# A change to a kernel

A Trainium2 kernel in raw Bass. Each change is traced through the code before it is run; then its result is given, and at the end why.

## The inputs

From the reference program:

~~~python
kernel_name = 'mk_xattn_seq_d4_seqx_r8_d173a5'
~~~

The reference program's inputs, by name, type and shape:

~~~text
x: float32 [4, 256, 256]
ctx_2048: float32 [4, 256, 256]
mask_BxS2_bf1: bool [4, 256]
mask_Bx1xSxS2_ff0: float32 [4, 1, 256, 256]
L0_xattn_Wq: float32 [256, 256]
L0_xattn_Wk: float32 [256, 256]
L0_xattn_Wv: float32 [256, 256]
L0_xattn_Wo: float32 [256, 256]
L0_xattn_ln_gamma: float32 [256]
L0_xattn_ln_beta: float32 [256]
L0_xattn_gate: float32 [1]
L1_xattn_ln1_w: float32 [256]
L1_xattn_ln1_b: float32 [256]
L1_xattn_ln2_w: float32 [256]
L1_xattn_ln2_b: float32 [256]
L1_xattn_maa_x: float32 [256]
L1_xattn_maa_w: float32 [256]
L1_xattn_maa_k: float32 [256]
L1_xattn_maa_v: float32 [256]
L1_xattn_maa_r: float32 [256]
L1_xattn_maa_g: float32 [256]
L1_xattn_maa_w1: float32 [256, 160]
L1_xattn_maa_w2: float32 [5, 32, 256]
L1_xattn_time_decay: float32 [256]
L1_xattn_decay_w1: float32 [256, 64]
L1_xattn_decay_w2: float32 [64, 256]
L1_xattn_faaaa: float32 [32, 8, 1]
L1_xattn_Wr: float32 [256, 256]
L1_xattn_Wk: float32 [256, 256]
L1_xattn_Wv: float32 [256, 256]
L1_xattn_Wg: float32 [256, 256]
L1_xattn_Wo: float32 [256, 256]
L1_xattn_gn_w: float32 [256]
L1_xattn_gn_b: float32 [256]
L1_xattn_fmaa_k: float32 [256]
L1_xattn_fmaa_r: float32 [256]
L1_xattn_fWk: float32 [256, 256]
L1_xattn_fWr: float32 [256, 256]
L1_xattn_fWv: float32 [256, 256]
L2_xattn_Wq: float32 [256, 256]
L2_xattn_bq: float32 [256]
L2_xattn_Wk: float32 [256, 64]
L2_xattn_bk: float32 [64]
L2_xattn_Wv: float32 [256, 64]
L2_xattn_bv: float32 [64]
L2_xattn_Wo: float32 [256, 256]
L2_xattn_bo: float32 [256]
L2_xattn_gamma: float32 [256]
L2_xattn_beta: float32 [256]
L3_xattn_ln1_scale: float32 [256]
L3_xattn_ln1_offset: float32 [256]
L3_xattn_wq1: float32 [256, 2048]
L3_xattn_bq1: float32 [2048]
L3_xattn_wk1: float32 [256, 2048]
L3_xattn_bk1: float32 [2048]
L3_xattn_wv1: float32 [256, 2048]
L3_xattn_bv1: float32 [2048]
L3_xattn_wo1: float32 [2048, 256]
L3_xattn_bo1: float32 [256]
L3_xattn_bias_k1: float32 [1, 1, 16, 128]
L3_xattn_bias_v1: float32 [1, 1, 16, 128]
L3_xattn_ln2_scale: float32 [256]
L3_xattn_ln2_offset: float32 [256]
L3_xattn_wq2: float32 [256, 2048]
L3_xattn_bq2: float32 [2048]
L3_xattn_wk2: float32 [256, 2048]
L3_xattn_bk2: float32 [2048]
L3_xattn_wv2: float32 [256, 2048]
L3_xattn_bv2: float32 [2048]
L3_xattn_wo2: float32 [2048, 256]
L3_xattn_bo2: float32 [256]
L3_xattn_bias_k2: float32 [1, 1, 16, 128]
L3_xattn_bias_v2: float32 [1, 1, 16, 128]
L3_xattn_ln_mlp_scale: float32 [256]
L3_xattn_ln_mlp_offset: float32 [256]
L3_xattn_w_fc1: float32 [256, 1024]
L3_xattn_b_fc1: float32 [1024]
L3_xattn_w_fc2: float32 [1024, 256]
L3_xattn_b_fc2: float32 [256]
~~~

## The kernel

This version passes the check below. Parts that the changes do not touch are left out, as marked.

~~~python
from contextlib import ExitStack
import numpy as np
import concourse.bass as bass
from concourse import mybir
ALU = mybir.AluOpType
ACT = mybir.ActivationFunctionType
AX_X = mybir.AxisListType.X
F32 = mybir.dt.float32
BF16 = mybir.dt.bfloat16
U8 = mybir.dt.uint8
P = 128
B, S, C = 4, 256, 256
N = B * S
TQ = S // P
KC = C // P
# ... lines 16 to 20 left out
HEADS1, DIM1, MIX, DMIX, DDEC = 32, 8, 5, 32, 64
# ... lines 22 to 25 left out
BF16_ONES = float(np.array([0x3f803f80], np.uint32).view(np.float32)[0])
# ... lines 27 to 36 left out
class Chain:
    def __init__(self, eng, sem):
        self.eng, self.sem, self.n = eng, sem, 0
    def link(self, ins):
        self.n += 1
        ins.then_inc(self.sem, 1)
        self.eng.wait_ge(self.sem, self.n)
def build(nc, d, out):
    with ExitStack() as ctx:
        def sb(name, shape, dt=F32):
            return ctx.enter_context(nc.sbuf_tensor(name, shape, dt))
# ... lines 48 to 50 left out
            return ctx.enter_context(nc.semaphore(name))
        J0, J1, S0, S1 = (bank(n) for n in ("J0", "J1", "S0", "S1"))
        TT, OO = (ctx.enter_context(nc.psum_tensor(n, [P, 1024], F32)) for n in ("TT", "OO"))
        T0, T1, O0, O1 = TT[:, 0:512], TT[:, 512:1024], OO[:, 0:512], OO[:, 512:1024]
# ... lines 55 to 61 stand in the diff
        ctxT = sb("ctxT", [P, KC, N])
        weights_a = sb("weights_a", [P, 4 * 4096 + HEADS3])
        early = sb("early", [P, 4 * 4096 + HEADS3])
        km0 = sb("km0", [P, 16 * S])
# ... lines 66 to 84 left out
        WEIGHTS = ["L0_q", "L0_k", "L0_v", "L0_o", "L1_r", "L1_k", "L1_v", "L1_g", "L1_o", "L1_fk", "L1_fr",
# ... lines 86 to 165 left out
        QK = sb("QK", [P, 2, 2, 260])
# ... lines 167 to 196 left out
        def take_variance(dve, chain, eps, rstd, var_ready):
# ... lines 198 to 200 left out
            dve.tensor_scalar(rstd[:, :, :], moments[:, :, 1:2], eps, None, ALU.add).then_inc(var_ready, 1)
# ... lines 202 to 214 left out
        def step(name):
            if name not in steps:
                steps[name] = sem(name)
            return steps[name]
# ... lines 219 to 246 left out
        def project(pe, bank_, weight, moving, n_out, done_sem):
# ... lines 248 to 251 left out
            if done_sem is not None:
                mm.then_inc(done_sem, 1)
        def project_tokens(pe, bank_, src, weight, n, done_sem):
            for t in range(TQ):
                for k in range(KC):
                    mm = pe.matmul(bank_[:, t * S:t * S + n], src[:, k, t * P:(t + 1) * P], weight(k),
                                   start=(k == 0), stop=(k == KC - 1))
            mm.then_inc(done_sem, 1)
# ... lines 260 to 303 left out
        def front_act(layer, act, b, bank_x, bank_a):
# ... lines 305 to 309 left out
            if layer in (0, 2):
                act.activation(hT[:, :, 0:S], two(bank_x), ACT.Copy).then_inc(hT_ready, 1)
# ... lines 312 to 336 left out
        def fetch_q(dve, a, g, h):
            scale = float(DIM3) ** -0.5
            dve.wait_ge(qk_done, g + 1)
            dve.tensor_scalar(QK[:, h % 2, 0, 0:S], J0[:, 0:S], head_cols(f"bq{a + 1}")[:, h:h + 1],
                              scale, ALU.add, ALU.mult).then_inc(q_ready, 1)
        def bias_rows_pool(pool, a):
            pool.memset(dm, 0.0).then_inc(dm_ready, 1)
            pool.wait_ge(dm_ready, 3 * a + 1)
            pool.tensor_tensor(dm[:, 0:HEADS3 * 33 - 32:33], head_cols(f"bias_v{a + 1}"), head_cols(f"bv{a + 1}"),
                               ALU.subtract).then_inc(dm_ready, 1)
# ... lines 347 to 355 left out
        def bias_rows_act(act, a, bank_):
            act.wait_ge(v17_done, a + 1)
            act.activation(v17[a], bank_[:, 0:C], ACT.Copy).then_inc(v17_ready, 1)
# ... lines 359 to 440 left out
        def split0(eng, n, ready, done_sem, turn, step_sem, at):
            eng.wait_ge(ready, turn)
            exact, rest, parts = exact0[n], rest0[n], parts0[n]
            eng.tensor_tensor(rest, exact, parts[:, 0, :], ALU.subtract).then_inc(step_sem, 1)
            eng.wait_ge(step_sem, at + 1)
            eng.tensor_copy(parts[:, 1, :], rest).then_inc(step_sem, 1)
            eng.wait_ge(step_sem, at + 2)
            eng.tensor_tensor(parts[:, 2, :], rest, parts[:, 1, :], ALU.subtract).then_inc(done_sem, 1)
# ... lines 449 to 479 left out
        def stacked_first():
            def pe_program(pe):
# ... lines 482 to 556 left out
                pe.wait_ge(loaded["ident"], 16)
# ... lines 558 to 632 left out
            def act_program(act):
                def fetch_x(b, bank_):
# ... lines 635 to 637 left out
                    act.activation(hT[:, :, 0:S], two(bank_), ACT.Copy).then_inc(h0_ready, 1)
# ... lines 639 to 646 left out
                def fetch_keys(b, bank_):
# ... lines 648 to 652 left out
                    act.activation(parts0["k"][:, 0, :], bank_[:, :], ACT.Copy).then_inc(keys0_ready, 1)
# ... lines 654 to 668 left out
                def fetch_maxima(m):
# ... lines 670 to 672 left out
                    act.activation(max_rows0, O1[0:PARTS * HEADS_AT, 0:S], ACT.Copy).then_inc(max0_rows_ready, 1)
                    act.wait_ge(max0_rows_ready, m + 1)
                    act.dma_start(q_rows0[m % 4][ROWS0:ROWS0 + PARTS, 1, :, :], max_rows0).then_inc(max0_landed, 16)
                def copy_od(n):
# ... lines 677 to 679 left out
                    act.activation(QT[:, :, :], two(J1), ACT.Copy).then_inc(od0_copied, 1)
                def fetch_on(n):
# ... lines 682 to 684 left out
                    act.activation(OT[:, n % 2, :], J0[:, 0:S], ACT.Copy).then_inc(ot0_ready, 1)
# ... lines 686 to 723 left out
            def pool_program(pool):
# ... lines 725 to 739 left out
                def split_maxima(m):
# ... lines 741 to 747 left out
                    for a in range(PARTS - 1):
# ... lines 749 to 753 left out
                        if a == 0:
                            pool.tensor_tensor(max_work0, max_work0, part, ALU.subtract).then_inc(max0_step, 1)
                            pool.wait_ge(max0_step, at + 4)
                    pool.tensor_tensor(max_split0[:, :, 2 * HEADS_AT:], max_work0,
                                       max_split0[:, :, HEADS_AT:2 * HEADS_AT], ALU.subtract).then_inc(max0_split, 1)
# ... lines 759 to 777 left out
            def dve_program(dve):
# ... lines 779 to 816 left out
                def add_out(b):
                    dve.wait_ge(out0_done, b + 1)
                    x_b = x_of(b).rearrange("p t c -> p (t c)")
                    dve.scalar_tensor_tensor(out=x_b, in0=J0[:, :], scalar=gate[:, 1:2], in1=x_b,
                                             op0=ALU.mult, op1=ALU.add).then_inc(x0_added, 1)
# ... lines 822 to 830 left out
                dve.tensor_scalar(mask0, mask_bytes, 1.0, BIG, ALU.subtract, ALU.mult).then_inc(mask_ready, 1)
                dve.tensor_scalar(mask0T, mask_bytesT, 1.0, BIG, ALU.subtract, ALU.mult).then_inc(mask_ready, 1)
                dve.wait_ge(mask_ready, 2)
                dve.tensor_scalar(mask0, mask0, 2.0, None, ALU.mult).then_inc(mask_ready, 1)
                dve.tensor_scalar(mask0T, mask0T, 2.0, None, ALU.mult).then_inc(mask_ready, 1)
# ... lines 836 to 872 left out
        UNITS = B * HEADS3
# ... lines 874 to 878 left out
        def project_ahead(pe, bank_, u):
            a, b, t, quarter, h, pair = unit(u)
# ... lines 881 to 889 left out
        def copy_ahead(act, bank_, u):
# ... lines 891 to 894 left out
            if h is None:
                act.activation(ahead_out[:, u % 2, :], bank_[:, :], ACT.Copy).then_inc(ahead_copied, 1)
# ... lines 897 to 899 left out
        def store_ahead(sp, u):
            a, b, t, quarter, h, pair = unit(u)
# ... lines 902 to 951 left out
        def split_into(pool, exact, parts, rest_, n, at, done_sem):
            pool.tensor_tensor(rest_[0:n, :], exact[0:n, :], parts[0][0:n, :], ALU.subtract).then_inc(split_step, 1)
# ... lines 954 to 1056 left out
        def stacked_attention():
# ... lines 1058 to 1217 left out
            def act_program(act):
# ... lines 1219 to 1229 left out
                def fetch_maxima(m):
# ... lines 1231 to 1233 left out
                    act.activation(max_rows, J0[0:PARTS * SLOTS2, 0:S], ACT.Copy).then_inc(max_rows_ready, 1)
                    act.wait_ge(max_rows_ready, m + 1)
                    act.dma_start(q_rows[m // 2 % 2][72:72 + PARTS, m % 2, :, :], max_rows).then_inc(max_landed, 16)
                def copy_od(n):
# ... lines 1238 to 1240 left out
                    act.activation(QT[:, :, :], two(J1), ACT.Copy).then_inc(od_copied, 1)
                def fetch_on(n, bank_):
# ... lines 1243 to 1245 left out
                    act.activation(OT[:, n % 2, :], bank_[:, 0:S], ACT.Copy).then_inc(ot2_ready, 1)
                def fetch_x2(b):
                    act.wait_ge(x2_flipped, b)
                    act.activation(hT[:, :, 0:S], two(J0), ACT.Copy).then_inc(h2_ready, 1)
# ... lines 1250 to 1277 left out
            def pool_program(pool):
                def split_maxima(m):
# ... lines 1280 to 1284 left out
                    pool.tensor_scalar(max_work, src, -1.0, 0.0, ALU.mult, ALU.add).then_inc(max_work_step, 1)
                    pool.wait_ge(max_work_step, at + 1)
                    for a in range(PARTS - 1):
# ... lines 1288 to 1292 left out
                        if a == 0:
                            pool.tensor_tensor(max_work, max_work, part, ALU.subtract).then_inc(max_work_step, 1)
                            pool.wait_ge(max_work_step, at + 4)
                    pool.tensor_tensor(max_split[:, :, 2 * SLOTS2:], max_work, max_split[:, :, SLOTS2:2 * SLOTS2],
                                       ALU.subtract).then_inc(max_split_ready, 1)
                def add_mask(at):
                    b, kt = at // CHUNKS2 // 2, chunk_order[at % CHUNKS2][0]
                    both = shifted[at % 2].rearrange("p (a n) -> p a n", a=4)
                    pool.wait_ge(copied2, act_halves(2 * at + 1))
                    pool.tensor_tensor(both, both, mask2T[:, b * TQ + kt, :].unsqueeze(1).to_broadcast([P, 4, S]),
                                       ALU.add).then_inc(summed2, 1)
                def scale_out(b):
# ... lines 1305 to 1307 left out
                    pool.tensor_tensor(xn[:, :, :], xn[:, :, :], gamma, ALU.mult).then_inc(gamma_step, 1)
                    pool.wait_ge(gamma_step, b + 1)
                    pool.tensor_tensor(x_of(b), xn[:, :, :], beta, ALU.add).then_inc(scaled2, 1)
# ... lines 1311 to 1345 left out
            def dve_program(dve):
# ... lines 1347 to 1369 left out
                def fetch_values(b):
# ... lines 1371 to 1376 left out
                    for t in range(TQ):
                        for j in range(2):
                            ins = dve.tensor_tensor(v_pad[b % 2][:, t, :, j, 8 * j:8 * j + 8], src[:, t, :, j, :],
                                                    bias[:, :, j, :], ALU.add)
                    ins.then_inc(values2_ready, 1)
                def normalise(n, bank_):
# ... lines 1383 to 1389 left out
                    dve.tensor_tensor(On[:, 0, :].rearrange("p (a j d) -> p a j d", j=2, d=DIM2),
                                      od[:, :, 0:16].rearrange("p a (j d) -> p a j d", j=2),
                                      sums_.unsqueeze(3).to_broadcast([P, 16, 2, DIM2]), ALU.mult)\
                        .then_inc(on2_ready, 1)
                def add_out(b, bank_):
# ... lines 1395 to 1397 left out
                    dve.tensor_tensor(xn[:, :, :], two(bank_), x_of(b), ALU.add).then_inc(x2_added, 1)
                    dve.wait_ge(x2_added, b + 1)
                def add_bias():
                    bo = row("L2_xattn_bo").unsqueeze(1).to_broadcast([P, TQ, C])
                    chain.link(dve.tensor_tensor(xn[:, :, :], xn[:, :, :], bo, ALU.add))
# ... lines 1403 to 1439 left out
                add_out(B - 1, O0)
# ... lines 1441 to 1448 left out
        EACH = UNITS // B
        IN_SCAN = 8
        def rwkv_block():
# ... lines 1452 to 1456 left out
            exp_ready, decay_ready = step("exp_ready"), step("decay_ready")
            k_done, v_done, r_done, g_done = (step(f"rwkv_{n}_done") for n in "kvrg")
            k_ready, v_ready, r_ready, g_ready = (step(f"rwkv_{n}_ready") for n in "kvrg")
# ... lines 1460 to 1465 stand in the diff
            yg_ready, yg_flipped, ygT_ready = step("yg_ready"), step("yg_flipped"), step("ygT_ready")
            out_done, x_ready = step("out_done"), step("x_ready")
            xc_flipped, xc_ready, sxc_ready = step("xc_flipped"), step("xc_ready"), step("sxc_ready")
            xk2_ready, xr2_ready = step("xk2_ready"), step("xr2_ready")
            fk_done, fr_done, relu_ready = step("fk_done"), step("fr_done"), step("relu_ready")
            kk_ready, rr_ready, fv_done = step("kk_ready"), step("rr_ready"), step("fv_done")
# ... lines 1472 to 1477 left out
            def scratch(half, at, n=KC * S):
                return [km0[:, :], km1][half][:, at:at + n]
            def pair(v):
                return v.rearrange("p (a n) -> p a n", a=2)
# ... lines 1482 to 1488 stand in the diff
                return weights_a[:, i * 520:i * 520 + n]
            xcT = pair(late(0, KC * (S + 1)))
            sxc, xk2, xr2, relu, kk, rr, ygT = (pair(late(i)) for i in range(1, 8))
            xc = late(8).rearrange("p (t c) -> p t c", t=TQ)
            start = scratch(1, 3588, KC * DIM1).rearrange("p (a j) -> p a j", a=2)
# ... lines 1494 to 1498 left out
            ruk = pair(PT[:, 1, :])
            v_tok = V
            yv = probs[:, 0, 0:512]
            tmp = probs[:, 1, 0:512]
            yv3, tmp3 = (v.rearrange("p (h j) -> p h j", j=DIM1) for v in (yv, tmp))
# ... lines 1504 to 1506 left out
            mix_banks = [S0, S1, T1, O0, O1]
            gated_w, gated_b = xf[4], xf[0]
            spread_banks = [T0, J1]
            heads_tile = P // DIM1
            select = mask_b[:, :, :].rearrange("p t n -> p (t n)").bitcast(BF16)
            rest = aT[:, :, :].rearrange("p k n -> p (k n)")
            halves_of_on = On[:, :, :].rearrange("p t n -> p (t n)").bitcast(BF16)
            v_parts = [halves_of_on[:, 0:512], halves_of_on[:, 512:1024],
# ... lines 1515 to 1523 left out
            def pe_program(pe):
                pe.wait_ge(loaded["w1"], 16 * 17)
                pe.wait_ge(loaded["ahead"], 16)
                def flip_out():
                    flip(pe, T0, yv.rearrange("p (t c) -> p t c", t=TQ), yg_flipped)
                def project_out(turn):
                    pe.wait_ge(ygT_ready, turn)
                    project_tokens(pe, T0, ygT, lambda k: w["L1_o"][:, k, :], C, out_done)
# ... lines 1532 to 1540 left out
                def project_fr(turn):
                    pe.wait_ge(xr2_ready, turn)
                    pe.wait_ge(g_ready, 1)
                    if turn > 1:
                        pe.wait_ge(rr_ready, turn - 1)
                    project_tokens(pe, O0, xr2, lambda k: w["L1_fr"][:, k, :], C, fr_done)
                def project_fv(turn):
                    pe.wait_ge(kk_ready, turn)
                    project_tokens(pe, T1, kk, lambda k: w["L1_fv"][:, k, :], C, fv_done)
                def main(b, b_before, following, b_next):
                    u0 = b * EACH
                    def ahead_late(n):
                        u = u0 + 1 + IN_SCAN + n
                        if n >= 2:
                            pe.wait_ge(ahead_copied, u - 1)
                        project_ahead(pe, (S0, S1)[n % 2], u)
                    if b == B // 2:
                        pe.wait_ge(loaded["ahead_k1"], 16)
                    project_ahead(pe, O1, u0)
                    if b_before is not None:
# ... lines 1561 to 1568 left out
                    if b_before is not None:
# ... lines 1570 to 1582 left out
                    def spread(j):
                        if j >= 2:
                            pe.wait_ge(kv_ready, j - 1)
                        for n, part in enumerate(v_parts):
                            mm = pe.matmul(spread_banks[j % 2][:, :], select[:, j * P:(j + 1) * P], part,
                                           start=(n == 0), stop=(n == len(v_parts) - 1))
                        mm.then_inc(spread_done, 1)
                    pe.wait_ge(xv_ready, 1)
                    project(pe, J1, lambda k, o: w["L1_v"][:, k, o * P:(o + 1) * P], xf[2], KC, vT_done)
                    if b_before is not None:
                        flip_xc(1)
                    pe.wait_ge(xf_ready, 1)
                    for k in range(KC):
                        mm = pe.matmul(J0[0:DDEC, 0:S], dec1[:, k, :], xf[0][:, k, :], start=(k == 0), stop=(k == KC - 1))
                    mm.then_inc(dec1_done, 1)
                    pe.wait_ge(xf_ready, 2)
                    project(pe, S0, lambda k, o: w["L1_k"][:, k, o * P:(o + 1) * P], xf[1], KC, k_done)
# ... lines 1600 to 1604 left out
                    pe.wait_ge(xf_ready, 3)
                    project(pe, T1, lambda k, o: w["L1_r"][:, k, o * P:(o + 1) * P], xf[3], KC, r_done)
                    if b_before is None:
                        pe.wait_ge(select_ready, 1)
# ... lines 1609 to 1626 stand in the diff
                        if j == 1:
                            pe.wait_ge(ruk_ready, 1)
                            pe.wait_ge(k_ready, 1)
                            for t in range(TQ):
# ... lines 1631 to 1639 stand in the diff
                            if j == 2:
                                project_fr(1)
                            if j == 4:
                                project_fv(1)
                        if j == 5:
                            pe.wait_ge(v_ready, 1)
                            front_pe(following, pe, S1, None)
                        if j == 0:
                            pe.wait_ge(exp_ready, 1)
                        else:
                            pe.wait_ge(ahead_copied, u0 + 1 + j)
# ... lines 1651 to 1662 stand in the diff
                        ahead_late(2)
                        project_out(2)
                        ahead_late(3)
                        ahead_late(4)
                        flip_xc(2)
                        ahead_late(5)
                        project_fk(2)
                        project_fr(2)
# ... lines 1671 to 1677 stand in the diff
                def fetch_out(turn):
                    act.wait_ge(yg_flipped, turn)
                    act.activation(ygT, two(T0), ACT.Copy).then_inc(ygT_ready, 1)
                def fetch_xc(b, turn):
                    if turn > 1:
                        act.wait_ge(xr2_ready, turn - 1)
                    act.activation(xcT[:, :, 0:1], ctxT[:, :, bass.ds(b * S, 1)], ACT.Copy)
# ... lines 1685 to 1689 left out
                def square_relu(turn):
# ... lines 1691 to 1693 left out
                    act.activation(relu, two(T1), ACT.Relu).then_inc(relu_ready, 1)
                    act.wait_ge(relu_ready, turn)
                    act.activation(kk, relu, ACT.Square).then_inc(kk_ready, 1)
                def sigmoid_r(turn):
# ... lines 1698 to 1700 left out
                    act.activation(rr, two(O0), ACT.Sigmoid).then_inc(rr_ready, 1)
                def fetch_fv(turn):
                    act.wait_ge(fv_done, turn)
                    act.wait_ge(kk_ready, turn)
                    act.activation(relu, two(T1), ACT.Copy).then_inc(fv_read, 1)
                def main(b, b_before, following, b_next):
                    u0 = b * EACH
                    def late(n):
                        copy_ahead(act, (S0, S1)[n % 2], u0 + 1 + IN_SCAN + n)
                    copy_ahead(act, O1, u0)
                    if b_before is not None:
                        fetch_out(1)
                    act.wait_ge(lora_done, 1)
                    act.activation(lora, J0[:, 0:S], ACT.Tanh)
# ... lines 1715 to 1720 stand in the diff
                    act.activation(v_parts[1], rest, ACT.Copy).then_inc(split, 1)
                    if b_before is not None:
                        fetch_xc(b_before, 1)
                    act.wait_ge(k_done, 1)
                    act.activation(kT, two(S0), ACT.Copy).then_inc(k_ready, 1)
                    act.wait_ge(rest_ready, 2)
                    act.activation(v_parts[2], rest, ACT.Copy).then_inc(v_parts_ready, 1)
# ... lines 1728 to 1731 left out
                    ins.then_inc(exp_ready, 1)
                    act.wait_ge(exp_ready, 1)
                    act.activation(wT, wT, ACT.Exp, scale=-1.0).then_inc(decay_ready, 1)
# ... lines 1735 to 1740 stand in the diff
                        act.activation(state[j % 2][:, :, 0:1], start[:, :, j:j + 1], ACT.Copy)\
                            .then_inc(start_ready, 1)
                    first_state(0)
                    first_state(1)
                    act.wait_ge(v_done, 1)
                    act.activation(v_tok[:, :, :], two(S1), ACT.Copy).then_inc(v_ready, 1)
                    first_state(2)
                    act.wait_ge(g_done, 1)
                    act.activation(silu_g, two(O0), ACT.Silu).then_inc(g_ready, 1)
                    copy_ahead(act, J0, u0 + 1)
# ... lines 1751 to 1756 stand in the diff
                        if b_before is not None:
                            if j == 3:
                                square_relu(1)
                            if j == 4:
                                sigmoid_r(1)
# ... lines 1762 to 1767 stand in the diff
                    copy_ahead(act, J0, u0 + 8)
                    if following == 2:
                        keys2_act(act, J1, 0, 1)
# ... lines 1771 to 1787 left out
                    else:
                        for n in range(2, EACH - 1 - IN_SCAN):
                            late(n)
                runs(act, "act", main)
            def pool_program(pool):
# ... lines 1793 to 1798 left out
                for k in range(KC):
                    ins = pool.tensor_scalar(bq_scaled[:, k:k + 1], col("bq_by_step", k), DIM2 ** -0.5, 0.0,
                                             ALU.mult, ALU.add)
                ins.then_inc(bq_ready, 1)
                for j in range(DIM1):
                    ins = pool.tensor_copy(
                        select[:, j * P:(j + 1) * P].rearrange("p (h i) -> p h i", i=DIM1),
                        ident[:, j:P:DIM1].unsqueeze(2).to_broadcast([P, heads_tile, DIM1]))
# ... lines 1807 to 1809 left out
                def finish_tail(b, turn):
                    pool.wait_ge(rr_ready, turn)
                    pool.wait_ge(fv_read, turn)
                    pool.tensor_tensor(relu, relu, rr, ALU.mult).then_inc(tail_step, 1)
                    pool.wait_ge(tail_step, turn)
                    pool.tensor_tensor(x_of(b), x_of(b), relu, ALU.add).then_inc(tail_done, 1)
                def main(b, b_before, following, b_next):
# ... lines 1817 to 1820 left out
                    if b_before is not None:
                        root_of_tail(1)
                    for n, f in enumerate(ORDER[1:4]):
                        pool.wait_ge(mix_ready, n + 1)
                        pool.tensor_tensor(xf[f], mixed[(n + 1) % 2], hT[:, :, 1:S + 1], ALU.add)\
                            .then_inc(xf_ready, 1)
                    pool.wait_ge(g_ready, 1)
                    pool.tensor_tensor(gated_w, silu_g, row("L1_xattn_gn_w").unsqueeze(1).to_broadcast([P, TQ, C]),
                                       ALU.mult)
                    pool.tensor_tensor(gated_b, silu_g, row("L1_xattn_gn_b").unsqueeze(1).to_broadcast([P, TQ, C]),
                                       ALU.mult).then_inc(gates_ready, 1)
                    pool.wait_ge(v_ready, 1)
                    pool.wait_ge(bonus_ready, 1)
                    pool.tensor_tensor(tmp3, v_tok[:, :, :].rearrange("p t (h j) -> p (t h) j", j=DIM1),
                                       bonus.unsqueeze(2).to_broadcast([P, TQ * HEADS1, DIM1]), ALU.mult)\
                        .then_inc(bonus_times_v, 1)
                    if b_before is not None:
                        finish_tail(b_before, 1)
# ... lines 1839 to 1844 left out
            def dve_program(dve):
                dve.wait_ge(loaded["ctxT"], 32)
                def main(b, b_before, following, b_next):
                    chain = Chain(dve, dve_chain)
                    def add_out(b, turn):
                        dve.wait_ge(out_done, turn)
                        dve.tensor_tensor(x_of(b), two(T0), x_of(b), ALU.add).then_inc(x_ready, 1)
# ... lines 1852 to 1857 left out
                    def mix_channels(turn):
# ... lines 1859 to 1861 left out
                        dve.tensor_tensor(sxc, xcT[:, :, 0:S], xcT[:, :, 1:S + 1], ALU.subtract)\
                            .then_inc(sxc_ready, 1)
                        dve.wait_ge(sxc_ready, turn)
                        for n, dst, ready in (("k", xk2, xk2_ready), ("r", xr2, xr2_ready)):
                            for k in range(KC):
                                ins = dve.scalar_tensor_tensor(out=dst[:, k, :], in0=sxc[:, k, :],
                                                               scalar=col("L1_xattn_fmaa_" + n, k),
                                                               in1=xcT[:, k, 1:S + 1], op0=ALU.mult, op1=ALU.add)
                            ins.then_inc(ready, 1)
                    dve.tensor_tensor(sx[:, :, :], hT[:, :, 0:S], hT[:, :, 1:S + 1], ALU.subtract).then_inc(sx_ready, 1)
                    dve.wait_ge(sx_ready, 1)
                    for k in range(KC):
                        ins = dve.scalar_tensor_tensor(out=xxx[:, k, :], in0=sx[:, k, :], scalar=col("L1_xattn_maa_x", k),
                                                       in1=hT[:, k, 1:S + 1], op0=ALU.mult, op1=ALU.add)
# ... lines 1876 to 1878 left out
                    if b_before is not None:
                        add_out(b_before, 1)
                    def mix(n, f):
# ... lines 1882 to 1886 left out
                        for k in range(KC):
                            ins = dve.scalar_tensor_tensor(out=mixed[n % 2][:, k, :],
                                                           in0=mix_banks[f][:, k * S:(k + 1) * S],
                                                           scalar=col("L1_xattn_maa_" + "wkvrg"[f], k),
                                                           in1=sx[:, k, :], op0=ALU.add, op1=ALU.mult)
                        if n in (1, 2, 3):
                            ins.then_inc(mix_ready, 1)
                        else:
                            chain.link(ins)
                            dve.tensor_tensor(xf[f], mixed[n % 2], hT[:, :, 1:S + 1], ALU.add)\
                                .then_inc(xv_ready if n == 0 else xg_ready, 1)
                    mix(0, ORDER[0])
                    mix(1, ORDER[1])
                    if b_before is not None:
                        normalise_xc(b_before, 1)
                    mix(2, ORDER[2])
                    dve.wait_ge(split, 1)
                    dve.tensor_tensor(rest, J1[:, :], v_parts[0], ALU.subtract).then_inc(rest_ready, 1)
                    mix(3, ORDER[3])
                    dve.wait_ge(split, 2)
                    dve.tensor_tensor(rest, rest, v_parts[1], ALU.subtract).then_inc(rest_ready, 1)
# ... lines 1908 to 1913 stand in the diff
                            dve.wait_ge(state_ready, j - 1)
                        dve.tensor_tensor(kv[j % 2], kT, two(spread_banks[j % 2]), ALU.mult).then_inc(kv_ready, 1)
                    dve.wait_ge(k_ready, 1)
                    times_k(0)
                    dve.wait_ge(r_ready, 1)
                    dve.wait_ge(decay_ready, 1)
                    for k in range(KC):
                        ins = dve.scalar_tensor_tensor(out=ruk[:, k, :], in0=rT[:, k, :], scalar=col("L1_xattn_faaaa", k),
                                                       in1=kT[:, k, :], op0=ALU.mult, op1=ALU.mult)
                    ins.then_inc(ruk_ready, 1)
                    for j in range(DIM1):
                        dve.wait_ge(kv_ready, j + 1)
                        dve.wait_ge(start_ready, j + 1)
                        if j >= 2:
                            dve.wait_ge(read_ready, j - 1)
                        for half in range(KC):
                            ins = dve.tensor_tensor_scan(state[j % 2][:, half, 1:S + 1], wT[:, half, :],
                                                         kv[j % 2][:, half, :], start[:, half, j:j + 1],
                                                         ALU.mult, ALU.add)
                        ins.then_inc(state_ready, 1)
# ... lines 1934 to 1945 stand in the diff
                                                        op0=ALU.mult, op1=ALU.add))
                    chain.link(dve.tensor_tensor(tmp, yv, yv, ALU.mult))
                    chain.link(dve.tensor_reduce(var, tmp3, AX_X, ALU.add))
                    dve.tensor_scalar(var, var, 1.0 / DIM1, EPS, ALU.mult, ALU.add).then_inc(gvar_ready, 1)
                    dve.wait_ge(groot_ready, 1)
                    chain.link(dve.reciprocal(root, root))
                    chain.link(dve.tensor_tensor(mean, root, root, ALU.mult))
                    chain.link(dve.tensor_tensor(mean, mean, var, ALU.mult))
                    chain.link(dve.tensor_scalar(mean, mean, -0.5, 1.5, ALU.mult, ALU.add))
                    chain.link(dve.tensor_tensor(root, root, mean, ALU.mult))
                    wide_rstd = root.unsqueeze(2).to_broadcast([P, TQ * HEADS1, DIM1])
                    chain.link(dve.tensor_tensor(yv3, yv3, wide_rstd, ALU.mult))
                    y_t = yv.rearrange("p (t c) -> p t c", t=TQ)
                    dve.wait_ge(gates_ready, 1)
                    chain.link(dve.tensor_tensor(y_t, y_t, gated_w, ALU.mult))
                    dve.tensor_tensor(y_t, y_t, gated_b, ALU.add).then_inc(yg_ready, 1)
# ... lines 1962 to 2001 left out
        def wide_stream():
            avT = km0[:, 0:2 * S].rearrange("p (i n) -> p i n", i=2)
            P_ = [probs[:, i, :].rearrange("p (q n) -> p q n", q=TQ) for i in (0, 1)]
            L_ = [[S0, S1], [O0, O1]]
# ... lines 2006 to 2009 left out
            def pe_program(pe):
                def logits(n):
# ... lines 2012 to 2019 left out
                    for qt in range(TQ):
                        mm = pe.matmul(L_[n % 2][qt][:, 0:T], QK[:, n % 2, 0, qt * P:(qt + 1) * P],
# ... lines 2022 to 2099 left out
            def act_program(act):
# ... lines 2101 to 2109 left out
                def fetch_turned(n):
# ... lines 2111 to 2113 left out
                    act.activation(PT[:, n % 2, :], T0[:, :], ACT.Copy).then_inc(pt3_ready, 1)
# ... lines 2115 to 2122 left out
                for n in range(ITEMS3):
# ... lines 2124 to 2131 left out
                    if h == HEADS3 - 1:
                        act.wait_ge(weights3_flipped, g + 1)
                        act.activation(w17, J0[:, 0:S], ACT.Copy).then_inc(w17_ready, 1)
# ... lines 2135 to 2155 left out
            def dve_program(dve):
# ... lines 2157 to 2173 left out
                def fetch_query(n):
                    g, a, h = of(n)
                    dve.wait_ge(q3_done, n - AHEAD + 1)
                    dve.tensor_scalar(QK[:, n % 2, 0, 0:S], J0[:, 0:S], head_cols(f"bq{a + 1}")[:, h:h + 1],
                                      float(DIM3) ** -0.5, ALU.add, ALU.mult).then_inc(q3_ready, 1)
# ... lines 2179 to 2222 left out
        def mlp():
# ... lines 2224 to 2282 left out
            def dve_program(dve):
# ... lines 2284 to 2290 left out
                def add_bias(b):
                    bias = row("L3_xattn_b_fc2").unsqueeze(1).to_broadcast([P, TQ, C])
                    dve.tensor_tensor(x_of(b), x_of(b), bias, ALU.add).then_inc(bias5_added, 1)
                normalise(1)
                add_bias(0)
                for b in range(B):
# ... lines 2297 to 2302 left out
                    dve.tensor_tensor(x_of(b), two(outs[b % 2]), x_of(b), ALU.add).then_inc(mlp_out, 1)
# ... lines 2304 to 2313 left out
        def _(sp):
            def load(dst, name, group, src=None):
                sp.dma_start(dst, d[name] if src is None else src).then_inc(loaded[group], 16)
# ... lines 2317 to 2356 left out
            for i in range(len(programs["pe"]) - 1):
# ... lines 2358 to 2360 left out
                elif i == 1:
                    load(ahead_k[1], "wk2", "ahead_k1", split_k(d["L3_xattn_wk2"]))
                    load(mask2, "mask2", "w2", d["mask2"].rearrange("(t p) s -> p t s", p=P))
                    for b in range(B):
                        for n in range(EACH):
                            if b == B - 1 and n == 1 + IN_SCAN + 2:
# ... lines 2367 to 2370 left out
                            store_ahead(sp, b * EACH + n)
# ... lines 2372 to 2400 left out
def kernel(**inputs):
    import concourse.bacc as bacc
    from concourse.bass_utils import run_bass_kernel_spmd
    a = {k: np.ascontiguousarray(v) for k, v in inputs.items()}
    def t(name):
        return np.ascontiguousarray(a[name].T)
# ... lines 2407 to 2411 left out
    arrays = {
        "x": a["x"].reshape(N, C),
        "ctx": a["ctx_2048"].reshape(N, C),
        "ctxT": np.ascontiguousarray(a["ctx_2048"].reshape(N, C).T),
        "state0": np.ascontiguousarray(a["ctx_2048"][:, 2:2 + DIM1].reshape(B, KC, P, DIM1)
                                       .transpose(2, 0, 1, 3)).reshape(P, B, KC * DIM1),
        "mask0": a["mask_BxS2_bf1"].reshape(N).view(np.uint8),
        "mask0T": np.ascontiguousarray(a["mask_BxS2_bf1"].reshape(B * TQ, P).T).view(np.uint8),
# ... lines 2420 to 2426 stand in the diff
        "L1_fv": t("L1_xattn_fWv"),
        "L1_w1": a["L1_xattn_maa_w1"], "L1_w2": a["L1_xattn_maa_w2"].reshape(MIX * DMIX, C),
        "L1_dec1": a["L1_xattn_decay_w1"], "L1_dec2": a["L1_xattn_decay_w2"],
# ... lines 2430 to 2437 left out
    a["bk_by_dim"] = np.resize(a["L2_xattn_bk"].reshape(KV2, DIM2).T, C)
    arrays["cols"] = np.concatenate(
        [a[n].reshape(KC, P).T for n in COLS] + [a["L3_xattn_" + n].reshape(HEADS3, P).T for n in HEAD_COLS]
        + [a["L3_xattn_b_fc1"].reshape(FF // P, P).T], axis=1)
    arrays["rows"] = np.stack([np.resize(a[n], C) for n in ROWS])
    arrays = {k: np.ascontiguousarray(v) for k, v in arrays.items()}
    nc = bacc.Bacc("TRN2", target_bir_lowering=False, num_devices=1)
    dram = {k: nc.dram_tensor("in_" + k, v.shape, mybir.dt.from_np(v.dtype), kind="ExternalInput").ap()
# ... lines 2446 to 2450 left out
~~~

## The check

Each version is built for the chip and then run in the instruction-level simulator with its race detector on. The run must end, and the outputs must be finite and agree with the reference within bounds. A version can fail by a data race, a semaphore race, a deadlock, NaN or inf, wrong values, a read of memory that it has not written, or a refusal by the build. The simulator fills memory that was never written with NaN and refuses most reads of bytes that still belong to an earlier tile. The race detector takes semaphore waits and drains, with what follows from them, as order. Queue order serves between TensorE's matmuls and transposes, except in the row-tile case below; on another engine it does not order a compute instruction's write after an earlier compute instruction's read, whatever the distance. It also counts as data races, when nothing orders them, two engines on one PSUM bank and 32-partition quadrant, reads included; two matmuls from different row tiles of one tiling mode into one bank and quadrant; and two Pool instructions in which different Q7 cores both read or both write the same 16 partitions, the cores being counted from each operand's start partition. A wait on an engine's compute instruction covers its earlier compute instructions. Most reads of SBUF or PSUM bytes last written under another tensor's name are refused, padding included.

## Change 1, to the kernel above

~~~diff
--- before.py
+++ after.py
@@ -55,7 +55,7 @@
         def two(x):
             return x[:, :].rearrange("p (a n) -> p a n", a=2)
         ident = sb("ident", [P, P])
-        head8 = sb("head8", [P, P // DIM1])
+        head8 = sb("head8", [P, 32])
         cols = sb("cols", [P, N_COLS])
         rows = sb("rows", [P, len(ROWS), C])
         x_tok = sb("x_tok", [P, B * TQ, C])
@@ -1460,6 +1460,7 @@
             spread_done, kv_ready, start_ready = step("spread_done"), step("kv_ready"), step("start_ready")
             start_here, split, rest_ready = step("start_here"), step("split"), step("rest_ready")
             vT_done, v_parts_ready = step("vT_done"), step("v_parts_ready")
+            v_kept, y_copied, y_turned = step("v_kept"), step("y_copied"), step("y_turned")
             state_ready, read_ready, y_done = step("state_ready"), step("read_ready"), step("y_done")
             ruk_ready, bonus_done, bonus_ready = step("ruk_ready"), step("bonus_done"), step("bonus_ready")
             bonus_times_v = step("bonus_times_v")
@@ -1482,7 +1483,9 @@
             xf = [pair(scratch(0, i * 512)) for i in range(MIX)]
             rT, kT, wT = (pair(scratch(0, 512 * i)) for i in (5, 6, 7))
             kv = [pair(scratch(1, 512 * i)) for i in (0, 1)]
-            read = [pair(scratch(1, 512 * i)) for i in (2, 3)]
+            read = [pair(scratch(1, 512 * i)) for i in (2, 3)] + [xf[1], xf[3]]
+            yT = xf[2]
+            v_channels = pair(QK[:, :, :, :].rearrange("p a b n -> p (a b n)")[:, 256:768])
             state = [scratch(1, 2048 + 514 * i, 514).rearrange("p (a n) -> p a n", a=2) for i in (0, 1)]
             silu_g = scratch(1, 3076).rearrange("p (t c) -> p t c", t=TQ)
             def late(i, n=KC * S):
@@ -1609,18 +1612,29 @@
                     pe.wait_ge(v_parts_ready, 1)
                     spread(0)
                     spread(1)
-                    project_tokens(pe, S1, xf[2], lambda k: w["L1_v"][:, k, :], C, v_done)
+                    pe.wait_ge(v_kept, 1)
+                    for t in range(TQ):
+                        for k in range(KC):
+                            mm = pe.transpose(S1[:, t * S + k * P:t * S + (k + 1) * P],
+                                              v_channels[:, k, t * P:(t + 1) * P], ident[:, :])
+                    mm.then_inc(v_done, 1)
                     pe.wait_ge(xg_ready, 1)
                     project_tokens(pe, O0, xf[4], lambda k: w["L1_g"][:, k, :], C, g_done)
-                    def gather(j):
-                        pe.wait_ge(read_ready, j + 1)
+                    def gather(both):
+                        pe.wait_ge(read_ready, 2 * both + 2)
+                        if both == 2:
+                            pe.wait_ge(y_copied, 1)
+                        for n in range(4):
+                            mm = pe.matmul(O1[32 * n:32 * n + 32, both % 2 * S:(both % 2 + 1) * S], head8[:, :],
+                                           read[(2 * both + n // 2) % 4][:, n % 2, :], start=True, stop=True)
+                        mm.then_inc(y_done, 1)
+                    def turn_y(n, bank_):
+                        pe.wait_ge(y_copied, n + 1)
                         for t in range(TQ):
-                            for half in range(KC):
-                                at = t * C + half * P
-                                y = O1[:, at:at + P].rearrange("p (h j) -> p h j", j=DIM1)[:, :, j]
-                                mm = pe.matmul(y, read[j % 2][:, half, t * P:(t + 1) * P], head8[:, :],
-                                               start=True, stop=True)
-                        mm.then_inc(y_done, 1)
+                            for both in range(2):
+                                mm = pe.transpose(bank_[:, t * S + both * P:t * S + (both + 1) * P],
+                                                  yT[:, both, t * P:(t + 1) * P], ident[:, :])
+                        mm.then_inc(y_turned, 1)
                     for j in range(DIM1):
                         if j + 2 < DIM1:
                             spread(j + 2)
@@ -1631,9 +1645,14 @@
                                 for half in range(KC):
                                     at = t * HEADS1 + half * heads_tile
                                     mm = pe.matmul(S0[:, at:at + heads_tile], ruk[:, half, t * P:(t + 1) * P],
-                                                   head8[:, :], start=True, stop=True)
+                                                   head8[:, 0:heads_tile], start=True, stop=True)
                             mm.then_inc(bonus_done, 1)
-                        gather(j)
+                        if j % 2 == 1:
+                            gather(j // 2)
+                        if j == 6:
+                            if b_before is not None:
+                                pe.wait_ge(rr_ready, 1)
+                            turn_y(0, O0)
                         if b_before is not None:
                             if j == 0:
                                 project_fk(1)
@@ -1651,12 +1670,13 @@
                         project_ahead(pe, J0, u0 + 1 + j)
                     pe.wait_ge(bonus_ready, 1)
                     pe.wait_ge(hT_ready, 1)
+                    ahead_late(0)
+                    turn_y(1, O1)
                     if following == 2:
                         pe.wait_ge(loaded["w2"], 16 * 5)
                         keys2_pe(pe, J1, 0)
                         pe.wait_ge(ahead_copied, u0 + 1 + IN_SCAN)
                         queries2_pe(pe, J0)
-                        ahead_late(0)
                         ahead_late(1)
                         pe.wait_ge(yg_ready, 1)
                         flip_out()
@@ -1671,7 +1691,7 @@
                         ahead_late(6)
                         project_fv(2)
                     else:
-                        for n in range(EACH - 1 - IN_SCAN):
+                        for n in range(1, EACH - 1 - IN_SCAN):
                             ahead_late(n)
                 runs(pe, "pe", main)
             def act_program(act):
@@ -1715,6 +1735,7 @@
                     act.activation(lora_last, J0[0:DMIX, S:2 * S], ACT.Tanh).then_inc(lora_ready, 1)
                     act.wait_ge(vT_done, 1)
                     act.activation(v_parts[0], J1[:, :], ACT.Copy).then_inc(split, 1)
+                    act.activation(v_channels, two(J1), ACT.Copy).then_inc(v_kept, 1)
                     act.wait_ge(dec1_done, 1)
                     act.activation(decay_in, J0[0:DDEC, 0:S], ACT.Tanh).then_inc(dec1_ready, 1)
                     act.wait_ge(rest_ready, 1)
@@ -1735,6 +1756,11 @@
                     act.wait_ge(r_done, 1)
                     act.activation(rT, two(T1), ACT.Copy).then_inc(r_ready, 1)
                     act.wait_ge(start_here, 1)
+                    def keep_y(n):
+                        act.wait_ge(y_done, 2 * n + 2)
+                        if n == 1:
+                            act.wait_ge(y_turned, 1)
+                        act.activation(yT, two(O1), ACT.Copy).then_inc(y_copied, 1)
                     def first_state(j):
                         if j >= 2:
                             act.wait_ge(read_ready, j - 1)
@@ -1751,6 +1777,8 @@
                     for j in range(3, DIM1):
                         first_state(j)
                         copy_ahead(act, J0, u0 + j - 1)
+                        if j == 4:
+                            keep_y(0)
                         if j == 3:
                             act.wait_ge(bonus_done, 1)
                             act.activation(bonus, S0[:, 0:TQ * HEADS1], ACT.Copy).then_inc(bonus_ready, 1)
@@ -1762,6 +1790,7 @@
                             if j == 6:
                                 fetch_fv(1)
                     copy_ahead(act, J0, u0 + 7)
+                    keep_y(1)
                     act.wait_ge(xf_ready, 3)
                     act.wait_ge(xg_ready, 1)
                     front_act(following, act, b_next, S1, None)
@@ -1908,6 +1937,8 @@
                     mix(4, ORDER[4])
                     if b_before is not None:
                         mix_channels(1)
+                    def four(v, t):
+                        return v[:, t * C:(t + 1) * C].rearrange("p (a h j) -> p a h j", a=2, j=DIM1)
                     def times_k(j):
                         dve.wait_ge(spread_done, j + 1)
                         if j >= 2:
@@ -1934,12 +1965,18 @@
                         if j + 1 < DIM1:
                             times_k(j + 1)
                         dve.wait_ge(state_ready, j + 1)
-                        if j >= 2:
-                            dve.wait_ge(y_done, j - 1)
-                        dve.tensor_tensor(read[j % 2], rT, state[j % 2][:, :, 0:S], ALU.mult).then_inc(read_ready, 1)
+                        if j >= 4:
+                            dve.wait_ge(y_done, (j - 4) // 2 + 1)
+                        dve.tensor_tensor(read[j % 4], rT, state[j % 2][:, :, 0:S], ALU.mult).then_inc(read_ready, 1)
                     dve.wait_ge(bonus_times_v, 1)
-                    dve.wait_ge(y_done, DIM1)
-                    chain.link(dve.tensor_tensor(yv, O1[:, :], tmp, ALU.add))
+                    for n, bank_ in enumerate((O0, O1)):
+                        dve.wait_ge(y_turned, n + 1)
+                        for t in range(TQ):
+                            ins = dve.tensor_tensor(
+                                four(yv, t)[:, :, :, 4 * n:4 * n + 4],
+                                bank_[:, t * S:(t + 1) * S].rearrange("p (j a h) -> p a h j", j=4, a=2)[:, :, 0:heads_tile, :],
+                                four(tmp, t)[:, :, :, 4 * n:4 * n + 4], ALU.add)
+                    chain.link(ins)
                     chain.link(dve.tensor_reduce(mean, yv3, AX_X, ALU.add))
                     wide_mean = mean.unsqueeze(2).to_broadcast([P, TQ * HEADS1, DIM1])
                     chain.link(dve.scalar_tensor_tensor(out=yv3, in0=wide_mean, scalar=-1.0 / DIM1, in1=yv3,
@@ -2420,7 +2457,7 @@
         "mask2": a["mask_Bx1xSxS2_ff0"].reshape(N, S),
         "L0_xattn_gate": a["L0_xattn_gate"],
         "ident": np.eye(P, dtype=np.float32),
-        "head8": np.repeat(np.eye(P // 8, dtype=np.float32), 8, axis=0),
+        "head8": np.repeat(np.eye(P // 8, 32, dtype=np.float32), 8, axis=0),
         "L0_q": by_half(t("L0_xattn_Wq")), "L0_k": by_half(t("L0_xattn_Wk")), "L0_v": t("L0_xattn_Wv"), "L0_o": t("L0_xattn_Wo"),
         "L1_r": t("L1_xattn_Wr"), "L1_k": t("L1_xattn_Wk"), "L1_v": t("L1_xattn_Wv"), "L1_g": t("L1_xattn_Wg"),
         "L1_o": t("L1_xattn_Wo"), "L1_fk": t("L1_xattn_fWk"), "L1_fr": t("L1_xattn_fWr"),
~~~

### Trace

1. Hunks in order.
   - `head8` grows to 32 columns (SBUF). Three semaphores are added: `v_kept`, `y_copied`, `y_turned`.
   - `read` becomes four slots, adding `xf[1]` and `xf[3]`. `yT` is `xf[2]`. `v_channels` is QK flat columns 256:768.
   - PE: the value projection into S1 becomes four transposes of `v_channels`. `gather` works on pairs into O1 quadrants, and `turn_y` transposes `yT` into O0 or O1. The bonus matmul uses `head8[:, 0:heads_tile]`. `ahead_late(0)` moves ahead of the branch.
   - ACT: a copy of J1 into `v_channels` is added, along with `keep_y(0)` and `keep_y(1)`.
   - DVE: the waits on `y_done` change, and the final add reads O0 and O1.
   - Host: `head8` becomes [128, 32].

2. Shapes of `head8`. `np.eye(16, 32)` repeated 8 times along axis 0 gives [128, 32], which matches the SBUF tensor. Growth is 64 bytes per partition. Columns 16 to 31 are zeros, so all 32 output partitions of each quadrant are written. The bonus still uses 16 columns.

3. `gather(both)`: for n = 0..3 the output is O1[32n:32n+32, 256 columns], and the moving operand is `read[(2*both + n//2) % 4][:, n % 2, :]`. For both=0 the slots are 0,0,1,1; for both=1 they are 2,2,3,3; for both=2 they are 0,0,1,1 again. K is 128, so all four share one row tile and differ only in column tile. Each is a single start/stop matmul, so cleared written-bits lose nothing. `y_done` rises by one per pair, ending at 4.

4. Does DVE overwrite a `read` slot too early? At j=4 and j=5 it waits for `y_done` 1, which is gather(0), the reader of slots 0 and 1. At j=6 and j=7 it waits for 2, the reader of slots 2 and 3. First use: slot 2 is `xf[1]`, read by the k projection, and DVE has waited `k_ready`. Slot 3 is `xf[3]`, read by the r projection, and DVE has waited `r_ready`. Both reads are covered.

5. Is there a cycle among gather, `keep_y` and the scan? gather(1) at PE j=3 needs `read_ready` 4. ACT runs `keep_y(0)` in trip j=4 after copying unit u0+3, which PE projects at j=2. gather(2) at j=5 waits `y_copied` 1. turn_y(0) at j=6 follows. `keep_y(1)` needs `y_done` 4, from PE j=7, and `y_turned` 1, from j=6. ACT trip j=7 copies u0+6, projected at j=5, and u0+7 comes at j=6. No circular wait appears.

6. O1 and `yT` reuse. gather(2) overwrites O1 columns 0:256 after `y_copied` 1, and gather(3) overwrites 256:512 behind the same wait. `yT` is rewritten only after `act.wait_ge(y_turned, 1)`. turn_y(1, O1) overwrites O1 after `y_copied` 2. For O0, turn_y(0) waits `y_copied` 1, which on ACT follows `g_ready`, and `rr_ready` where the tail runs there. DVE reads each bank behind `y_turned`. These accesses are ordered.

7. Layout of the turned y. The transposed column within a bank is both*128 + 32n + h, with local j = 2*both + n//2 and half = n%2. The view `"p (j a h) -> p a h j", j=4, a=2` puts strides 64, 32 and 1 on j, a and h, so the indices agree. The `[:, :, 0:heads_tile, :]` slice drops the zero rows. O0 holds j 0..3 and O1 holds j 4..7, matching `4 * n:4 * n + 4`.

8. The transposed values. `v_channels[:, k, t*128...]` turned into S1 column t*256 + k*128 gives token-major V as before, and `pe.wait_ge(v_kept, 1)` orders the read after its writer. The S1 mix reading is ahead of this through the chain that led to `v_parts_ready`, as far as printed. QK's other uses in this block are in unseen lines.

9. The new ACT read of J1. ACT issues:
   `act.activation(v_parts[0], J1[:, :], ACT.Copy).then_inc(split, 1)`
   `act.activation(v_channels, two(J1), ACT.Copy).then_inc(v_kept, 1)`
   Who else touches J1 then? PE's `spread(1)` waits `v_parts_ready`, a later ACT instruction, so PE is ordered. DVE, however, runs `dve.wait_ge(split, 1)` and then `dve.tensor_tensor(rest, J1[:, :], v_parts[0], ALU.subtract).then_inc(rest_ready, 1)`.

10. Is that DVE read ordered against the second ACT read? `split` reaches 1 when the first copy completes, and nothing in that increment covers the `v_kept` copy behind it. `v_kept` is waited on only by PE, after `v_parts_ready`. In the other direction, ACT's `act.wait_ge(rest_ready, 1)` stands after the `v_kept` copy, so DVE's read does not precede it either. Both read all 128 partitions of bank J1.

11. Could `mix(2, ORDER[2])` before the DVE wait supply the order indirectly? Its opening waits are left out, but it reads a mix bank produced from `lora_ready`, which ACT raises before `vT_done`. It raises `mix_ready` itself, on which Pool waits. With `b_before` None in the first run, no tail step intervenes. No printed line links it to an ACT instruction after the `v_kept` copy.

12. The Trainium skill, in "PSUM — Partial Sum Buffer", states that a ScalarE read together with a VectorE read on one bank and quadrant raises `PSUM_COLLISION`, even on the same bytes. The check counts the pair as a race. Before the change, ACT's only J1 read ended before `split` rose. Now the collision is likely in time as well: DVE is released exactly when ACT starts its second full-bank read.

13. Weighing. The gather, turn and slot reuse close by their waits. The unordered ACT and DVE reads of J1 occur in the first batch and every later one, ahead of any scan work. Wrong values or a hang have no support in the printed lines. The forecast is a data race on PSUM bank J1.

Verdict before the run: it fails with a data race (chance of passing: 6 in 100).

### Result

The version failed with a data race.

~~~text
PsumBankConflict: PSUM bank conflict (core 0): DVE READ(J1) and the earlier Activation READ(J1) both use PSUM bank 1, partitions 0-31, and nothing orders them: the earlier instruction is Activation instruction #133 and engine DVE is only synchronized with Activation instructions through #132.
Prior Instruction I-10583 : ACT Activation out=[dt.float32@QK_set+256:[[1040, 128], [1, 512]]] in=[dt.float32@J1_set:[[512, 128], [1, 512]], 0, 1, 0] func=ActivationFunctionType.Copy  update:S[stage_28]++1
Current Instruction I-6995 : DVE TensorTensor wait:S[stage_24]>=1 out=[dt.float32@aT_set:[[512, 128], [1, 512]]] in=[dt.float32@J1_set:[[512, 128], [1, 512]], dt.bfloat16@On_set:[[1024, 128], [1, 512]]] op=AluOpType.subtract  update:S[stage_25]++1
~~~

## Trying a fix

Steps 9 and 10 found it: Activation #133 is the `v_kept` copy writing QK+256, while DVE I-6995's wait, `split` at 1, reaches only #132, the `v_parts[0]` copy. It is enough that the `split` increment follows both J1 reads; exchanging these two copies supplies that.

~~~diff
--- before.py
+++ after.py
@@ -1735,6 +1735,6 @@
                     act.activation(lora_last, J0[0:DMIX, S:2 * S], ACT.Tanh).then_inc(lora_ready, 1)
                     act.wait_ge(vT_done, 1)
+                    act.activation(v_channels, two(J1), ACT.Copy).then_inc(v_kept, 1)
                     act.activation(v_parts[0], J1[:, :], ACT.Copy).then_inc(split, 1)
-                    act.activation(v_channels, two(J1), ACT.Copy).then_inc(v_kept, 1)
                     act.wait_ge(dec1_done, 1)
                     act.activation(decay_in, J0[0:DDEC, 0:S], ACT.Tanh).then_inc(dec1_ready, 1)
~~~

With the exchange, `split` at 1 comes from the later copy and covers the earlier one, so DVE's J1 read follows both. No count, wait or byte of storage changes, and neither copy reads the other's output. The remaining risk is a fault that this early stop hid: a use of QK in left-out lines, or the new gather and turn path. The printed waits there close, which favours a pass. Chance of passing: 73 in 100.

The patched version passed the check.

The run confirms that the exchange closes the J1 pair and that nothing else stops the check; the patched version was not run on a chip. The patch cures the fault: `split` now rises after both Activation reads. It gives up only the freedom of DVE's read to overlap the `v_channels` copy, which was the fault, and keeps the whole change. A `dve.wait_ge(v_kept, 1)` before DVE's read of J1 would order the same pair; it was not run.

## Why change 1 failed

The deciding rule, two engines on one bank and quadrant with reads included, comes from the check and from the Trainium skill's PSUM page. Before the change `split` rose on the last ACT read of J1 in that stretch, which protected DVE's read. A chip can be harmed: colliding reads mostly return wrong data. Whether these two overlap in time was not run.

The trace in hindsight. The forecast of the trace was right, and steps 9 and 10 decided it. Step 12 overstates with "DVE is released exactly when ACT starts its second full-bank read": `dve.wait_ge(split, 1)` stands after `mix(2, ORDER[2])`, so DVE may arrive later and the overlap in time is possible, not fixed. Step 11 leaned on left-out waits inside `mix`, and the failing run settles that they give no order. Step 8 leaned on left-out lines for S1 and QK. The patched version keeps that code and passes, which settles it for the simulator only.

To carry over. When a change adds an access to a PSUM bank after the instruction whose increment releases another engine onto that bank, check that waits order the new access before or after the other engine's wherever they share a 32-partition quadrant, even if both only read.
